# A change to a kernel

A Trainium2 kernel in Tile for eight cores. Each change is traced through the code before it is run; then its result is given, and at the end why.

## The inputs

From the reference program:

~~~python
kernel_name = 'mk_adj_resnorm_d4_adj_r2_1aa055'
~~~

The reference program's inputs, by name, type and shape, before any split over the cores:

~~~text
x: bfloat16 [8, 1024, 128]
adj: bfloat16 [8, 1024, 1024]
nodemask: bfloat16 [8, 1024]
L0_gnn_Wq: bfloat16 [128, 128]
L0_gnn_Wk: bfloat16 [128, 128]
L0_gnn_Wv: bfloat16 [128, 128]
L0_gnn_Wo: bfloat16 [128, 128]
L0_gnn_bo: bfloat16 [128]
L1_gnn_W_w: bfloat16 [128, 128]
L1_gnn_W_b: bfloat16 [128]
L1_gnn_a_w: bfloat16 [256]
L1_gnn_a_b: bfloat16 [1]
L2_gnn_W: bfloat16 [128, 128]
L2_gnn_bW: bfloat16 [128]
L2_gnn_wai: bfloat16 [1, 128]
L2_gnn_bai: bfloat16 [1]
L2_gnn_waj: bfloat16 [1, 128]
L2_gnn_baj: bfloat16 [1]
L3_gnn_W: bfloat16 [128, 128]
L3_gnn_b: bfloat16 [128]
~~~

## The kernel

This version passes the check below.

~~~python
import contextlib
import concourse.bass as bass
from concourse import mybir
from concourse.libnrt import PhysicalAddress, get_dma_mask_from_physical, logical_to_physical_core_id
from concourse.masks import make_identity
BF = mybir.dt.bfloat16
F32 = mybir.dt.float32
ACT = mybir.ActivationFunctionType
OP = mybir.AluOpType
PSUM = bass.MemoryType.PSUM
EPS = 1e-5
def input_shard_spec():
    ax = ("core_a", "core_b", "hbm")
    return {
        "x": (ax, None, None),
        "adj": (ax, None, None),
        "nodemask": (ax, None),
    }
def kernel(tc, ins, outs):
    nc = tc.nc
    out = outs[0]
    NB = 8
    pe, dve, act, pool = nc.tensor, nc.vector, nc.scalar, nc.gpsimd
    QBS = [(0, 1), (1, 2), (3, 2), (5, 2), (7, 1)]
    with contextlib.ExitStack() as es:
        cst = es.enter_context(tc.tile_pool(name="cst", bufs=1))
        big = es.enter_context(tc.tile_pool(name="big", bufs=1))
        wk = es.enter_context(tc.tile_pool(name="wk", bufs=2))
        sm = es.enter_context(tc.tile_pool(name="sm", bufs=4))
        ep = es.enter_context(tc.tile_pool(name="ep", bufs=9))
        pp = es.enter_context(tc.tile_pool(name="pp", bufs=9))
        psM = es.enter_context(tc.tile_pool(name="psM", bufs=1, space=PSUM))
        psA = es.enter_context(tc.tile_pool(name="psA", bufs=1, space=PSUM))
        ms = contextlib.ExitStack()
        ms.enter_context(tc.manual_schedule())
        x_nat = big.tile([128, NB, 128], BF, name="x_nat")
        nc.sync.dma_start(x_nat[:], ins["x"][0, :, :].rearrange("(p b) f -> p b f", b=NB))
        wn = [big.tile([128, 128], BF, name=f"wn{i}") for i in range(7)]
        wnames = ["L0_gnn_Wq", "L0_gnn_Wk", "L0_gnn_Wv", "L0_gnn_Wo", "L1_gnn_W_w", "L2_gnn_W", "L3_gnn_W"]
        act.dma_start(wn[1][:], ins[wnames[1]][:, :])
        act.dma_start(wn[0][:], ins[wnames[0]][:, :])
        act.preload_act_table_set("natural_log_exp_and_others")
        ident = cst.tile([128, 128], BF, name="ident")
        make_identity(nc, ident[:])
        cen = cst.tile([128, 128], BF, name="cen")
        pool.tensor_scalar(cen[:], ident[:], 1.0 / 128.0, None, op0=OP.subtract)
        av = ins["adj"][0, :, :].rearrange("(p b) j -> p b j", b=NB)
        an = [None] * NB
        for b0, nb in [(0, 1)]:
            t = big.tile([128, nb, 1024], BF, name=f"an{b0}")
            nc.sync.dma_start(t[:], av[:, b0:b0 + nb, :])
            for i in range(nb):
                an[b0 + i] = t[:, i, :]
        nc.sync.dma_start(wn[2][:], ins[wnames[2]][:, :])
        for b0, nb in [(1, 2), (3, 2), (5, 3)]:
            t = big.tile([128, nb, 1024], BF, name=f"an{b0}")
            nc.sync.dma_start(t[:], av[:, b0:b0 + nb, :])
            for i in range(nb):
                an[b0 + i] = t[:, i, :]
        for i in range(3, 7):
            nc.sync.dma_start(wn[i][:], ins[wnames[i]][:, :])
        cols = cst.tile([128, 8], BF, name="cols")
        nc.sync.dma_start(cols[:, 0:1], ins["L1_gnn_a_w"][128:256].unsqueeze(1))
        nc.sync.dma_start(cols[:, 1:2], ins["L2_gnn_wai"][0, :].unsqueeze(1))
        nc.sync.dma_start(cols[:, 2:3], ins["L2_gnn_waj"][0, :].unsqueeze(1))
        nc.sync.dma_start(cols[:, 3:4], ins["L2_gnn_bW"][:].unsqueeze(1))
        nc.sync.dma_start(cols[:, 4:5], ins["L2_gnn_bai"][:].partition_broadcast(128))
        nc.sync.dma_start(cols[:, 5:6], ins["L2_gnn_baj"][:].partition_broadcast(128))
        rows = cst.tile([1, 4, 128], BF, name="rows")
        for i, n in enumerate(["L0_gnn_bo", "L1_gnn_W_b", "L2_gnn_bW", "L3_gnn_b"]):
            nc.sync.dma_start(rows[:, i, :], ins[n][:].unsqueeze(0))
        pid = nc.sync.partition_id()
        nmask = cst.tile([128, NB], BF, name="nmask")
        nc.sync.dma_start(nmask[:], ins["nodemask"][0, :].rearrange("(p b) -> p b", b=NB))
        ones1 = cst.tile([1, 128], BF, name="ones1")
        dve.memset(ones1[:], 1.0)
        epst = cst.tile([128, 2], F32, name="epst")
        dve.memset(epst[:, 0:1], EPS)
        dve.memset(epst[:, 1:2], 1.0 + 1e-8)
        hmb = cst.tile([128, 8, 256], BF, name="hmb")
        hm = cst.tile([128, 8], F32, name="hm")
        dve.memset(hm[:], 1.0)
        pool.affine_select(out=hm[:], in_=hm[:], pattern=[[-16, 8]], compare_op=OP.is_ge, fill=0.0, base=0, channel_multiplier=1)
        pool.affine_select(out=hm[:], in_=hm[:], pattern=[[16, 8]], compare_op=OP.is_ge, fill=0.0, base=15, channel_multiplier=-1)
        dve.tensor_copy(hmb[:], hm[:].unsqueeze(2).to_broadcast([128, 8, 256]))
        wrm = cst.tile([128, 512], BF, name="wrm")
        dve.memset(wrm[:], 0.0)
        xT = [big.tile([128, 512], BF, name=f"xT{i}") for i in range(2)]
        wT = [big.tile([128, 132], BF, name=f"wT{i}") for i in range(7)]
        wqk = big.tile([128, 2, 128], BF, name="wqk")
        kT = [big.tile([128, 512], BF, name=f"kT{i}") for i in range(2)]
        qmp = tc.alloc_tile_pool(name="qmp", bufs=1)
        qm = [qmp.tile([128, 8, 128 * nb], BF, name=f"qm{i}") for i, (b0, nb) in enumerate(QBS)]
        vp = [big.tile([128, 4, 8, 17], BF, name=f"vp{i}") for i in range(2)]
        AT = big.tile([128, NB, 1024], BF, name="AT")
        WT = big.tile([128, NB, 1024], BF, name="WT")
        MT = big.tile([128, NB, 1024], BF, name="MT")
        hs = big.tile([128, NB, 129], F32, name="hs")
        y1 = big.tile([128, NB, 128], BF, name="y1")
        x1b = big.tile([128, NB, 128], F32, name="x1b")
        g1 = big.tile([128, NB, 130], BF, name="g1")
        bias_bc = cst.tile([128, 2, 128], F32, name="bias_bc")
        wTa = big.tile([128, 4, 132], BF, name="wTa")
        rowc = cst.tile([1, 3, 132], BF, name="rowc")
        def tr(ps_ap, in_ap):
            pe.transpose(ps_ap, in_ap, ident[:])
        def xTb(b):
            return xT[b // 4][:, (b % 4) * 128:(b % 4 + 1) * 128]
        def kTb(b):
            return kT[b // 4][:, (b % 4) * 128:(b % 4 + 1) * 128]
        psS = tc.alloc_tile_pool(name="psS", bufs=3, space=PSUM)
        pwm = psS.tile([128, 512], F32, name="pwm", tag="s")
        for _ in range(7):
            pe.matmul(pwm[:], lhsT=wrm[:, 0:128], rhs=wrm[:], start=True, stop=True)
        pw = psM.tile([128, 2, 128], BF, name="pw", tag="m")
        tr(pw[:, 0, :], wn[1][:])
        tr(pw[:, 1, :], wn[0][:])
        px0 = psA.tile([128, 4, 128], BF, name="px0", tag="acc")
        for b in range(4):
            tr(px0[:, b, :], x_nat[:, b, :])
        dve.tensor_copy(wqk[:], pw[:])
        dve.tensor_copy(xT[0][:, 0:128], px0[:, 0, :])
        act.copy(xT[0][:, 128:512], px0[:, 1:4, :].rearrange("p b f -> p (b f)"))
        pq = psM.tile([128, 128], F32, name="pq", tag="m")
        pe.matmul(pq[:], lhsT=wqk[:, 1, :], rhs=xTb(0), start=True, stop=True)
        pk = psS.tile([128, 512], F32, name="pk", tag="s")
        pe.matmul(pk[:, 0:128], lhsT=wqk[:, 0, :], rhs=xTb(0), start=True, stop=True)
        qs0 = wk.tile([128, 256], BF, name="qs0", tag="qs")
        dve.tensor_copy(qs0[:, 0:128], pq[:])
        act.copy(kT[0][:, 0:128], pk[:, 0:128])
        for h in range(2):
            dve.tensor_tensor(out=qm[0][:, 4 * h:4 * h + 4, :], in0=hmb[:, 4 * h:4 * h + 4, 0:128], in1=qs0[:, 0:128].unsqueeze(1).to_broadcast([128, 4, 128]), op=OP.mult)
        pe.matmul(pk[:, 128:512], lhsT=wqk[:, 0, :], rhs=xT[0][:, 128:512], start=True, stop=True)
        act.copy(kT[0][:, 128:512], pk[:, 128:512])
        px1 = psS.tile([128, 4, 128], BF, name="px1", tag="s")
        for b in range(4):
            tr(px1[:, b, :], x_nat[:, 4 + b, :])
        dve.tensor_copy(xT[1][:], px1[:].rearrange("p b f -> p (b f)"))
        def at_block(b):
            pt = psM.tile([128, 8, 128], BF, name="pt", tag="m")
            for c in range(8):
                tr(pt[:, c, :], an[b][:, c:1024:8])
            yield
            dst = AT[:, :, b * 128:(b + 1) * 128]
            dve.tensor_copy(dst, pt[:])
            dve.tensor_scalar(WT[:, :, b * 128:(b + 1) * 128], dst, 1e-6, None, op0=OP.add)
            yield
            yield
            dve.tensor_scalar(MT[:, :, b * 128:(b + 1) * 128], dst, 0.0, None, op0=OP.is_gt)
            yield
        def q_block(qi):
            b0, nb = QBS[qi]
            pq = psM.tile([128, 256], F32, name="pq", tag="m")
            for i in range(nb):
                pe.matmul(pq[:, i * 128:(i + 1) * 128], lhsT=wqk[:, 1, :], rhs=xTb(b0 + i), start=True, stop=True)
            yield
            qs = wk.tile([128, 256], BF, name="qs", tag="qs")
            dve.tensor_copy(qs[:, 0:128 * nb], pq[:, 0:128 * nb])
            yield
            yield
            dve.tensor_tensor(out=qm[qi][:], in0=hmb[:, :, 0:128 * nb], in1=qs[:, 0:128 * nb].unsqueeze(1).to_broadcast([128, 8, 128 * nb]), op=OP.mult)
            yield
        def k_half1():
            pk = psM.tile([128, 512], F32, name="pk", tag="m")
            pe.matmul(pk[:], lhsT=wqk[:, 0, :], rhs=xT[1][:], start=True, stop=True)
            yield
            dve.tensor_copy(kT[1][:], pk[:])
            yield
        def v_half(hf):
            if hf == 0:
                pw = psM.tile([128, 128], BF, name="pw", tag="m")
                tr(pw[:], wn[2][:])
                yield
                dve.tensor_copy(wT[2][:, 0:128], pw[:])
                yield
            pool.memset(vp[hf][:, :, :, 16:17], 1.0)
            pv = psM.tile([128, 4, 128], F32, name="pv", tag="m")
            for b in range(4):
                pe.matmul(pv[:, b, :], lhsT=xT[hf][:, b * 128:(b + 1) * 128], rhs=wT[2][:, 0:128], start=True, stop=True)
            yield
            dve.tensor_copy(vp[hf][:, :, :, 0:16], pv[:].rearrange("p b (h d) -> p b h d", d=16))
            yield
        wai_bc = cst.tile([128, 128], BF, name="wai_bc")
        bw_bc = cst.tile([128, 128], BF, name="bw_bc")
        wsum = cst.tile([128, 1], BF, name="wsum")
        va = cst.tile([128, 128], BF, name="va")
        cab = cst.tile([128, 2], F32, name="cab")
        def weights_a():
            pw2 = psM.tile([128, 4, 128], F32, name="pw2", tag="m")
            for i in range(4):
                pe.matmul(pw2[:, i, :], lhsT=wn[3 + i][:], rhs=(cen if i < 3 else ident)[:], start=True, stop=True)
            yield
            dve.tensor_copy(wTa[:, :, 0:128], pw2[:])
            pool.tensor_copy(wai_bc[:], cols[:, 1:2].to_broadcast([128, 128]))
            pool.tensor_copy(bw_bc[:], cols[:, 3:4].to_broadcast([128, 128]))
            pool.tensor_tensor(out=wsum[:], in0=cols[:, 1:2], in1=cols[:, 2:3], op=OP.add)
            rsum = cst.tile([1, 3], F32, name="rsum")
            dve.tensor_reduce(out=rsum[:], in_=rows[:, 0:3, :], axis=mybir.AxisListType.X, op=OP.add)
            pool.tensor_scalar(rsum[:], rsum[:], 1.0 / 128.0, None, op0=OP.mult)
            pool.memset(rowc[:], 0.0)
            for i in range(3):
                pool.tensor_scalar(rowc[:, i, 0:128], rows[:, i, :], rsum[:, i:i + 1], None, op0=OP.subtract)
            yield
        def weights_b():
            pr = psM.tile([128, 136], F32, name="pr", tag="m")
            pe.matmul(pr[:, 132:133], lhsT=wn[4][:], rhs=cols[:, 0:1], start=True, stop=True)
            pe.matmul(pr[:, 133:134], lhsT=wn[5][:], rhs=cols[:, 2:3], start=True, stop=True)
            pe.matmul(pr[:, 0:128], lhsT=wn[5][:], rhs=wai_bc[:], start=True, stop=True)
            pe.matmul(pr[:, 128:129], lhsT=bw_bc[:], rhs=wsum[:], start=True, stop=True)
            yield
            dve.tensor_copy(wTa[:, 1:3, 128], pr[:, 132:134])
            dve.tensor_copy(va[:], pr[:, 0:128])
            dve.tensor_copy(cab[:, 0:1], pr[:, 128:129])
            pool.tensor_tensor(out=cab[:, 1:2], in0=cols[:, 4:5], in1=cols[:, 5:6], op=OP.add)
            pool.tensor_tensor(out=cab[:, 1:2], in0=cab[:, 1:2], in1=cab[:, 0:1], op=OP.add)
            pool.tensor_scalar(cab[:, 1:2], cab[:, 1:2], -0.8, None, op0=OP.mult)
            pool.memset(g1[:, :, 129:130], 1.0)
            yield
            pb = psM.tile([128, 2, 128], F32, name="pb", tag="m")
            pe.matmul(pb[:, 0, :], lhsT=ones1[:], rhs=rowc[:, 1, 0:128], start=True, stop=True)
            pe.matmul(pb[:, 1, :], lhsT=ones1[:], rhs=rows[:, 3, :], start=True, stop=True)
            yield
            dve.tensor_copy(bias_bc[:], pb[:])
            yield
        st1 = cst.tile([128, NB, 6], F32, name="st1")
        rs1 = cst.tile([128, NB], F32, name="rs1")
        ef = cst.tile([128, NB], F32, name="ef")
        def post0(qi, acc):
            b0, nb = QBS[qi]
            bs = slice(b0, b0 + nb)
            r = sm.tile([128, 2, 8], F32, name="r", tag="r")
            dve.reciprocal(r[:, 0:nb, :], acc[:, 0:nb, :, 16])
            at = wk.tile([128, 2, 8, 16], BF, name="at", tag="at")
            dve.tensor_tensor(
                out=at[:, 0:nb].rearrange("p a h d -> p (a h) d"), in0=acc[:, 0:nb, :, 0:16].rearrange("p a h d -> p (a h) d"),
                in1=r[:, 0:nb].rearrange("p a h -> p (a h)").unsqueeze(2).to_broadcast([128, nb * 8, 16]), op=OP.mult)
            yield
            pt2 = psM.tile([128, 2, 128], BF, name="pt2", tag="m")
            for i in range(nb):
                tr(pt2[:, i, :], at[:, i, :, :].rearrange("p h d -> p (h d)"))
            yield
            atT = wk.tile([128, 2, 128], BF, name="atT", tag="atT")
            dve.tensor_copy(atT[:, 0:nb], pt2[:, 0:nb])
            yield
            po = psM.tile([128, 2, 128], F32, name="po", tag="m")
            for i in range(nb):
                pe.matmul(po[:, i, :], lhsT=xTb(b0 + i), rhs=cen[:], start=True, stop=False)
                pe.matmul(po[:, i, :], lhsT=ones1[:], rhs=rowc[:, 0, 0:128], start=False, stop=False)
                pe.matmul(po[:, i, :], lhsT=atT[:, i, :], rhs=wTa[:, 0, 0:128], start=False, stop=True)
            yield
            dve.tensor_copy(y1[:, bs, :], po[:, 0:nb])
            yield
            pt3 = psM.tile([128, 2, 128], BF, name="pt3", tag="m")
            for i in range(nb):
                tr(pt3[:, i, :], y1[:, b0 + i, :])
            yield
            yT = wk.tile([128, 2, 128], BF, name="yT", tag="yT")
            dve.tensor_copy(yT[:, 0:nb], pt3[:, 0:nb])
            mv = sm.tile([128, 2, 2], F32, name="mv", tag="mv")
            for i in range(nb):
                dve.bn_stats(out=st1[:, b0 + i, :], in_=y1[:, b0 + i, :])
            for i in range(nb):
                dve.bn_aggr(out=mv[:, i, :], in_=st1[:, b0 + i, :])
            yield
            ph = psM.tile([128, 2, 129], F32, name="ph", tag="m")
            for i in range(nb):
                pe.matmul(ph[:, i, :], lhsT=yT[:, i, :], rhs=wTa[:, 1, 0:129], start=True, stop=True)
            yield
            last = qi == len(QBS) - 1
            if not last:
                dve.tensor_copy(hs[:, bs, :], ph[:, 0:nb])
                src = hs[:, bs, :]
            else:
                src = ph
            yield
            if not last:
                yield
                yield
            act.activation(rs1[:, bs], mv[:, 0:nb, 1], ACT.Ln, bias=epst[:, 0:1])
            act.activation(rs1[:, bs], rs1[:, bs], ACT.Exp, scale=-0.5)
            for i in range(nb):
                act.activation(ef[:, b0 + i:b0 + i + 1], src[:, i, 128:129], ACT.Exp, scale=rs1[:, b0 + i:b0 + i + 1])
            for i in range(nb):
                b = b0 + i
                pool.tensor_scalar(x1b[:, b, :], y1[:, b, :], rs1[:, b:b + 1], None, op0=OP.mult)
                pool.tensor_tensor(out=x1b[:, b, :], in0=x1b[:, b, :], in1=bias_bc[:, 0, :], op=OP.add)
            yield
            if not last:
                yield
                yield
            for i in range(nb):
                b = b0 + i
                dve.tensor_scalar(g1[:, b, 0:128], src[:, i, 0:128], rs1[:, b:b + 1], ef[:, b:b + 1], op0=OP.mult, op1=OP.mult)
            (pool if not last else act).__getattribute__("tensor_copy" if not last else "copy")(g1[:, bs, 128], ef[:, bs])
            yield
        units = []
        for qi, (b0, nb) in enumerate(QBS):
            for kt in range(8):
                for g in range(nb):
                    units.append((qi, b0, nb, kt, g))
        NU = len(units)
        sc, pt_, accs = {}, {}, {}
        def emit_qk(u):
            qi, b0, nb, kt, g = units[u]
            nh = 8 // nb
            s = psS.tile([128, nh, 128 * nb], F32, name="s", tag="s")
            for w in range(2):
                hh = nh // 2
                pe.matmul(s[:, hh * w:hh * (w + 1), :], lhsT=kTb(kt), rhs=qm[qi][:, g * nh + hh * w:g * nh + hh * (w + 1), :], start=True, stop=True)
            sc[u] = s
        def emit_exp(u):
            qi, b0, nb, kt, g = units[u]
            nh = 8 // nb
            e = ep.tile([128, nh, 128 * nb], BF, name="e", tag="e")
            act.activation(e[:], sc.pop(u)[:], ACT.Exp, scale=0.25)
            pt_[u] = e
        def emit_wt(u, eng):
            qi, b0, nb, kt, g = units[u]
            nh = 8 // nb
            e = pt_[u]
            p = pp.tile([128, nh, 128 * nb], BF, name="p", tag="p")
            eng.tensor_tensor(
                out=p[:], in0=e[:],
                in1=WT[:, kt, b0 * 128:(b0 + nb) * 128].unsqueeze(1).to_broadcast([128, nh, 128 * nb]), op=OP.mult)
            pt_[u] = p
        def emit_av(u):
            qi, b0, nb, kt, g = units[u]
            nh = 8 // nb
            if kt == 0 and g == 0:
                accs[qi] = psA.tile([128, 2, 8, 17], F32, name="acc", tag="acc")
            acc = accs[qi]
            p = pt_.pop(u)
            for hh in range(nh):
                for i in range(nb):
                    pe.matmul(
                        acc[:, i, g * nh + hh, :], lhsT=p[:, hh, i * 128:(i + 1) * 128],
                        rhs=vp[kt // 4][:, kt % 4, g * nh + hh, :],
                        start=(kt == 0 and g == 0 and hh == 0 and i == 0), stop=(kt == 7), skip_group_check=True)
        bg = [at_block(0), k_half1(), q_block(1), v_half(0), v_half(1), at_block(1), at_block(2)]
        more = {8: [lambda: q_block(2), lambda: at_block(3), lambda: at_block(4), weights_a, weights_b],
                25: [lambda: q_block(3), lambda: at_block(5), lambda: at_block(6)],
                41: [lambda: q_block(4), lambda: at_block(7)]}
        def step_bg():
            while bg:
                try:
                    next(bg[0])
                    return
                except StopIteration:
                    bg.pop(0)
        ALAG = 6
        for u in range(3):
            emit_qk(u)
        step_bg()
        step_bg()
        step_bg()
        for u in range(NU + ALAG):
            if u < NU:
                emit_exp(u)
            if u and u + 2 < NU:
                emit_qk(u + 2)
            if u in more:
                bg.extend(f() for f in more[u])
            step_bg()
            if 0 <= u - 1 < NU:
                emit_wt(u - 1, pool if (u % 3 == 1 and 8 < u < NU - 6) else dve)
            step_bg()
            if u < 8:
                step_bg()
            if 0 <= u - ALAG < NU:
                ua = u - ALAG
                emit_av(ua)
                qi, b0, nb, kt, g = units[ua]
                if kt == 7 and g == nb - 1 and qi < len(QBS) - 1:
                    pg_ = post0(qi, accs[qi])
                    next(pg_)
                    bg.insert((1 if bg else 0) if qi else len(bg), pg_)
        while bg:
            step_bg()
        ms.close()
        psS.release()
        psL = es.enter_context(tc.tile_pool(name="psL", bufs=1, space=PSUM))
        ini = cst.tile([1, 2, 130], BF, name="ini")
        dve.memset(ini[:], 0.0)
        dve.memset(ini[:, :, 128:129], 1e-30)
        def new_acc(name, init):
            t = [psL.tile([128, 2, 130], F32, name=f"{name}{g}", tag=f"pa{g}") for g in range(4)]
            for g in range(4):
                pe.matmul(t[g][:], lhsT=ones1[:], rhs=init, start=True, stop=False, skip_group_check=True)
            return t
        def agg(pa, c, w, lhs, rhs, stop):
            for b in range(8):
                pe.matmul(pa[b // 2][:, b % 2, 0:w], lhsT=lhs(c, b), rhs=rhs, start=False, stop=stop, skip_group_check=True)
        zin = cst.tile([1, 2, 130], BF, name="zin")
        dve.memset(zin[:], 0.0)
        def ATb(c, b):
            return AT[:, c, b * 128:(b + 1) * 128]
        pa = new_acc("pa", zin[:])
        for _ in post0(len(QBS) - 1, accs[len(QBS) - 1]):
            pass
        for c in range(8):
            agg(pa, c, 130, ATb, g1[:, c, :], c == 7)
        x2 = big.tile([128, NB, 128], BF, name="x2")
        y2 = big.tile([128, NB, 128], BF, name="y2")
        g2 = big.tile([128, NB, 130], BF, name="g2")
        dis = cst.tile([128, NB], F32, name="dis")
        G = big.tile([128, 1024], BF, name="G")
        Fp = cst.tile([128, NB], F32, name="Fp")
        H = cst.tile([128, NB], F32, name="H")
        rd1 = cst.tile([128, NB], F32, name="rd1")
        ss2 = cst.tile([128, NB], F32, name="ss2")
        rs2 = cst.tile([128, NB], F32, name="rs2")
        db = big.tile([128, NB, 128], F32, name="db")
        x2T = big.tile([128, NB, 128], BF, name="x2T")
        def square(src, acc_):
            junk = wk.tile([128, 128], BF, name="junk", tag="junk", bufs=4)
            act.activation(junk[:], src, ACT.Square, accum_out=acc_)
        for g in range(4):
            bs = slice(2 * g, 2 * g + 2)
            dve.reciprocal(rd1[:, bs], pa[g][:, :, 128])
            for b in (2 * g, 2 * g + 1):
                dve.scalar_tensor_tensor(out=y2[:, b, :], in0=pa[g][:, b % 2, 0:128], scalar=rd1[:, b:b + 1], in1=x1b[:, b, :], op0=OP.mult, op1=OP.add)
                square(y2[:, b, :], ss2[:, b:b + 1])
            act.activation(rs2[:, bs], ss2[:, bs], ACT.Ln, scale=1.0 / 128.0, bias=epst[:, 0:1])
            act.activation(rs2[:, bs], rs2[:, bs], ACT.Exp, scale=-0.5)
            for b in (2 * g, 2 * g + 1):
                dve.tensor_scalar(x2[:, b, :], y2[:, b, :], rs2[:, b:b + 1], None, op0=OP.mult)
            pt = psL.tile([128, 2, 128], BF, name="pt", tag=f"x{g % 2}")
            for i in range(2):
                tr(pt[:, i, :], x2[:, 2 * g + i, :])
            dve.tensor_copy(x2T[:, bs, :], pt[:])
            if g % 2:
                pg = psA.tile([128, 512], F32, name="pg", tag="acc")
                pe.matmul(pg[:], lhsT=va[:], rhs=x2T[:, 2 * g - 2:2 * g + 2, :], start=True, stop=True)
                act.activation(G[:, (g // 2) * 512:(g // 2 + 1) * 512], pg[:], ACT.Exp, scale=-0.8, bias=cab[:, 1:2])
            pz = psM.tile([128, 2, 129], F32, name="pz", tag="m")
            for i in range(2):
                pe.matmul(pz[:, i, :], lhsT=ones1[:], rhs=rowc[:, 2, 0:129], start=True, stop=False)
                pe.matmul(pz[:, i, :], lhsT=x2T[:, 2 * g + i, :], rhs=wTa[:, 2, 0:129], start=False, stop=True)
            act.activation(Fp[:, bs], pz[:, :, 128], ACT.Exp, scale=0.2)
            act.activation(H[:, bs], pz[:, :, 128], ACT.Exp, scale=0.8)
            act.activation(g2[:, 2 * g, 0:128], pz[:, 0, 0:128], ACT.Copy, scale=Fp[:, 2 * g:2 * g + 1])
            dve.tensor_scalar(g2[:, 2 * g + 1, 0:128], pz[:, 1, 0:128], Fp[:, 2 * g + 1:2 * g + 2], None, op0=OP.mult)
            pool.tensor_copy(g2[:, bs, 128], Fp[:, bs])
        nH = cst.tile([128, NB], F32, name="nH")
        g2h = big.tile([128, NB, 130], BF, name="g2h")
        RELU = {1: pool, 2: dve, 4: pool, 5: dve, 7: dve}
        for c in RELU:
            pool.tensor_scalar(nH[:, c:c + 1], H[:, c:c + 1], -1.0, None, op0=OP.mult)
        for c in RELU:
            pool.tensor_scalar(g2h[:, c, 0:129], g2[:, c, 0:129], H[:, c:c + 1], None, op0=OP.mult)
        pa2 = new_acc("pb", ini[:])
        for c in range(8):
            t2 = ep.tile([128, 1024], BF, name="t2", tag="e")
            if c in RELU:
                act.activation(t2[:], G[:], ACT.Relu, bias=nH[:, c:c + 1])
            else:
                dve.tensor_scalar(t2[:], G[:], H[:, c:c + 1], None, op0=OP.max)
            p2 = pp.tile([128, 1024], BF, name="p2", tag="p")
            RELU.get(c, dve).tensor_tensor(out=p2[:], in0=t2[:], in1=MT[:, c, :], op=OP.mult)
            if c in RELU:
                agg(pa2, c, 129, lambda c, b: MT[:, c, b * 128:(b + 1) * 128], g2h[:, c, 0:129], False)
            agg(pa2, c, 129, lambda c, b: p2[:, b * 128:(b + 1) * 128], g2[:, c, 0:129], c == 7)
        for g in range(4):
            bs = slice(2 * g, 2 * g + 2)
            act.activation(dis[:, bs], pa[g][:, :, 129], ACT.Ln, bias=epst[:, 1:2])
        act.activation(dis[:], dis[:], ACT.Exp, scale=-0.5)
        for b in range(NB):
            pool.tensor_scalar(db[:, b, :], bias_bc[:, 1, :], dis[:, b:b + 1], None, op0=OP.mult)
        x3 = big.tile([128, NB, 128], BF, name="x3")
        y3 = big.tile([128, NB, 128], BF, name="y3")
        g3 = big.tile([128, NB, 128], BF, name="g3")
        ss3 = cst.tile([128, NB], F32, name="ss3")
        rs3 = cst.tile([128, NB], F32, name="rs3")
        rd3 = cst.tile([128, NB], F32, name="rd3")
        dr3 = cst.tile([128, NB], F32, name="dr3")
        mdis = cst.tile([128, NB], F32, name="mdis")
        y3T = big.tile([128, NB, 128], BF, name="y3T")
        pool.tensor_tensor(out=mdis[:], in0=dis[:], in1=nmask[:], op=OP.mult)
        for g in range(4):
            bs = slice(2 * g, 2 * g + 2)
            dve.reciprocal(rd3[:, bs], pa2[g][:, :, 128])
            for b in (2 * g, 2 * g + 1):
                dve.scalar_tensor_tensor(out=y3[:, b, :], in0=pa2[g][:, b % 2, 0:128], scalar=rd3[:, b:b + 1], in1=x2[:, b, :], op0=OP.mult, op1=OP.add)
                square(y3[:, b, :], ss3[:, b:b + 1])
            pt = psL.tile([128, 2, 128], BF, name="pt", tag=f"x{g % 2}")
            for i in range(2):
                tr(pt[:, i, :], y3[:, 2 * g + i, :])
            act.copy(y3T[:, bs, :], pt[:])
            act.activation(rs3[:, bs], ss3[:, bs], ACT.Ln, scale=1.0 / 128.0, bias=epst[:, 0:1])
            act.activation(rs3[:, bs], rs3[:, bs], ACT.Exp, scale=-0.5)
            pz = (psM if g % 2 else psA).tile([128, 2, 128], F32, name="pz", tag="m" if g % 2 else "acc")
            for i in range(2):
                pe.matmul(pz[:, i, :], lhsT=y3T[:, 2 * g + i, :], rhs=wTa[:, 3, 0:128], start=True, stop=True)
            dve.tensor_tensor(out=dr3[:, bs], in0=dis[:, bs], in1=rs3[:, bs], op=OP.mult)
            for b in (2 * g, 2 * g + 1):
                dve.scalar_tensor_tensor(out=g3[:, b, :], in0=pz[:, b % 2, :], scalar=dr3[:, b:b + 1], in1=db[:, b, :], op0=OP.mult, op1=OP.add)
                pool.tensor_scalar(x3[:, b, :], y3[:, b, :], rs3[:, b:b + 1], None, op0=OP.mult)
        x4 = [big.tile([128, 2, 128], BF, name=f"x4{g}") for g in range(4)]
        qmp.release()
        evp = es.enter_context(tc.tile_pool(name="evp", bufs=1))
        ev = [evp.tile([128, 7, 256], BF, name=f"ev{g}") for g in range(4)]
        ov = out[:, :, :].rearrange("r (p b) f -> p r (b f)", b=NB)
        y4 = big.tile([128, NB, 128], BF, name="y4")
        st4 = cst.tile([128, NB, 6], F32, name="st4")
        mv4 = cst.tile([128, NB, 2], F32, name="mv4")
        rs4 = cst.tile([128, NB], F32, name="rs4")
        with tc.collective(replica_groups=[list(range(8))], shared_outs=[e[:] for e in ev], sems=4) as cc:
            pa3 = new_acc("pc", zin[:])
            for c in range(8):
                agg(pa3, c, 128, ATb, g3[:, c, :], False)
                pe.matmul(pa3[c // 2][:, c % 2, 0:128], lhsT=ident[:], rhs=g3[:, c, :], start=False, stop=(c == 7), skip_group_check=True)
            for g in range(4):
                bs = slice(2 * g, 2 * g + 2)
                for b in (2 * g, 2 * g + 1):
                    rl = wk.tile([128, 128], BF, name="rl", tag="rl", bufs=4)
                    act.activation(rl[:], pa3[g][:, b % 2, 0:128], ACT.Relu, scale=mdis[:, b:b + 1])
                    dve.tensor_tensor(out=y4[:, b, :], in0=rl[:], in1=x3[:, b, :], op=OP.add)
                    dve.bn_stats(out=st4[:, b, :], in_=y4[:, b, :])
                    dve.bn_aggr(out=mv4[:, b, :], in_=st4[:, b, :])
                act.activation(rs4[:, bs], mv4[:, bs, 1], ACT.Ln, bias=epst[:, 0:1])
                act.activation(rs4[:, bs], rs4[:, bs], ACT.Exp, scale=-0.5)
                for b in (2 * g, 2 * g + 1):
                    dve.tensor_scalar(x4[g][:, b % 2, :], y4[:, b, :], mv4[:, b, 0:1], rs4[:, b:b + 1], op0=OP.subtract, op1=OP.mult)
                for arm in tc.SwitchCoreId([mybir.EngineType.Pool], n=128):
                    rank = arm.logical % 8
                    phys = [logical_to_physical_core_id(arm.logical - rank + q, arm.node_id_4, trn_type="TRN2") for q in range(8)]
                    masks = [get_dma_mask_from_physical(phys[q], phys[0]) for q in range(8)]
                    if rank:
                        pa_ = PhysicalAddress.from_phys(phys[0])
                        cc.remote_dma(ev[g][:, rank - 1, :], x4[g][:].rearrange("p b f -> p (b f)"), remote_sem=cc.sems[g],
                                      pid=pa_.pnc, routing_id=pa_.rid, dma_engine_mask=masks[rank])
                    else:
                        if g == 0:
                            cc.wait_entry_barrier(synchronizes=[])
                        cc.wait_inc(cc.sems[g], sum(bin(m).count("1") for m in masks[1:]), acquire=[ev[g][:]])
                with tc.If(pid == 0):
                    nc.sync.dma_start(ov[:, 0, g * 256:(g + 1) * 256], x4[g][:].rearrange("p b f -> p (b f)"))
                    nc.sync.dma_start(ov[:, 1:8, g * 256:(g + 1) * 256], ev[g][:])
~~~

## The check

Each version is built for the chip and then run in the instruction-level simulator with its race detector on. The run must end, and the outputs must be finite and agree with the reference within bounds. A version can fail by a data race, a semaphore race, a deadlock, NaN or inf, wrong values, a read of memory that it has not written, or a refusal by the build. The simulator fills memory that was never written with NaN and refuses most reads of bytes that still belong to an earlier tile. Tile gives a tile its slot at its first write; tiles of one tag take their slots in the order in which the code first writes them, while other ready work may be reordered; a deadlock over slots is found when the kernel is built.

## Change 1, to the kernel above

~~~diff
--- before.py
+++ after.py
@@ -21,7 +21,7 @@
     out = outs[0]
     NB = 8
     pe, dve, act, pool = nc.tensor, nc.vector, nc.scalar, nc.gpsimd
-    QBS = [(0, 1), (1, 2), (3, 2), (5, 2), (7, 1)]
+    QBS = [(0, 1), (1, 1), (2, 2), (4, 2), (6, 2)]
     with contextlib.ExitStack() as es:
         cst = es.enter_context(tc.tile_pool(name="cst", bufs=1))
         big = es.enter_context(tc.tile_pool(name="big", bufs=1))
@@ -30,6 +30,18 @@
         ep = es.enter_context(tc.tile_pool(name="ep", bufs=9))
         pp = es.enter_context(tc.tile_pool(name="pp", bufs=9))
         psM = es.enter_context(tc.tile_pool(name="psM", bufs=1, space=PSUM))
+        mbank = psM.tile([128, 2, 256], F32, name="mbank", tag="m")
+        turn = [0]
+        def half(shape, dt):
+            turn[0] ^= 1
+            v = mbank[:, turn[0], :]
+            n = 1
+            for d in shape[1:]:
+                n *= d
+            if dt is not F32:
+                v = v.bitcast(dt)
+            v = v[:, 0:n]
+            return v.rearrange("p (a b) -> p a b", b=shape[2]) if len(shape) == 3 else v
         psA = es.enter_context(tc.tile_pool(name="psA", bufs=1, space=PSUM))
         ms = contextlib.ExitStack()
         ms.enter_context(tc.manual_schedule())
@@ -112,7 +124,7 @@
         pwm = psS.tile([128, 512], F32, name="pwm", tag="s")
         for _ in range(7):
             pe.matmul(pwm[:], lhsT=wrm[:, 0:128], rhs=wrm[:], start=True, stop=True)
-        pw = psM.tile([128, 2, 128], BF, name="pw", tag="m")
+        pw = half([128, 2, 128], BF)
         tr(pw[:, 0, :], wn[1][:])
         tr(pw[:, 1, :], wn[0][:])
         px0 = psA.tile([128, 4, 128], BF, name="px0", tag="acc")
@@ -121,7 +133,7 @@
         dve.tensor_copy(wqk[:], pw[:])
         dve.tensor_copy(xT[0][:, 0:128], px0[:, 0, :])
         act.copy(xT[0][:, 128:512], px0[:, 1:4, :].rearrange("p b f -> p (b f)"))
-        pq = psM.tile([128, 128], F32, name="pq", tag="m")
+        pq = half([128, 128], F32)
         pe.matmul(pq[:], lhsT=wqk[:, 1, :], rhs=xTb(0), start=True, stop=True)
         pk = psS.tile([128, 512], F32, name="pk", tag="s")
         pe.matmul(pk[:, 0:128], lhsT=wqk[:, 0, :], rhs=xTb(0), start=True, stop=True)
@@ -136,21 +148,24 @@
         for b in range(4):
             tr(px1[:, b, :], x_nat[:, 4 + b, :])
         dve.tensor_copy(xT[1][:], px1[:].rearrange("p b f -> p (b f)"))
-        def at_block(b):
-            pt = psM.tile([128, 8, 128], BF, name="pt", tag="m")
-            for c in range(8):
-                tr(pt[:, c, :], an[b][:, c:1024:8])
-            yield
-            dst = AT[:, :, b * 128:(b + 1) * 128]
-            dve.tensor_copy(dst, pt[:])
-            dve.tensor_scalar(WT[:, :, b * 128:(b + 1) * 128], dst, 1e-6, None, op0=OP.add)
-            yield
-            yield
-            dve.tensor_scalar(MT[:, :, b * 128:(b + 1) * 128], dst, 0.0, None, op0=OP.is_gt)
-            yield
+        def at_block(b, eng=None):
+            for hf in range(2):
+                pt = half([128, 4, 128], BF)
+                for c in range(4):
+                    tr(pt[:, c, :], an[b][:, 4 * hf + c:1024:8])
+                yield
+                dve.tensor_copy(AT[:, 4 * hf:4 * hf + 4, b * 128:(b + 1) * 128], pt[:])
+                if hf:
+                    dve.tensor_scalar(WT[:, :, b * 128:(b + 1) * 128], AT[:, :, b * 128:(b + 1) * 128], 1e-6, None, op0=OP.add)
+                yield
+            if eng is None:
+                yield
+            (eng or dve).tensor_scalar(MT[:, :, b * 128:(b + 1) * 128], AT[:, :, b * 128:(b + 1) * 128], 0.0, None, op0=OP.is_gt)
+            if eng is None:
+                yield
         def q_block(qi):
             b0, nb = QBS[qi]
-            pq = psM.tile([128, 256], F32, name="pq", tag="m")
+            pq = half([128, 256], F32)
             for i in range(nb):
                 pe.matmul(pq[:, i * 128:(i + 1) * 128], lhsT=wqk[:, 1, :], rhs=xTb(b0 + i), start=True, stop=True)
             yield
@@ -161,24 +176,27 @@
             dve.tensor_tensor(out=qm[qi][:], in0=hmb[:, :, 0:128 * nb], in1=qs[:, 0:128 * nb].unsqueeze(1).to_broadcast([128, 8, 128 * nb]), op=OP.mult)
             yield
         def k_half1():
-            pk = psM.tile([128, 512], F32, name="pk", tag="m")
-            pe.matmul(pk[:], lhsT=wqk[:, 0, :], rhs=xT[1][:], start=True, stop=True)
-            yield
-            dve.tensor_copy(kT[1][:], pk[:])
-            yield
-        def v_half(hf):
-            if hf == 0:
-                pw = psM.tile([128, 128], BF, name="pw", tag="m")
+            for hf in range(2):
+                pk = half([128, 256], F32)
+                pe.matmul(pk[:], lhsT=wqk[:, 0, :], rhs=xT[1][:, hf * 256:(hf + 1) * 256], start=True, stop=True)
+                yield
+                dve.tensor_copy(kT[1][:, hf * 256:(hf + 1) * 256], pk[:])
+                yield
+        def v_quarter(q):
+            if q == 0:
+                pool.memset(vp[0][:, :, :, 16:17], 1.0)
+                pool.memset(vp[1][:, :, :, 16:17], 1.0)
+                pw = half([128, 128], BF)
                 tr(pw[:], wn[2][:])
                 yield
                 dve.tensor_copy(wT[2][:, 0:128], pw[:])
                 yield
-            pool.memset(vp[hf][:, :, :, 16:17], 1.0)
-            pv = psM.tile([128, 4, 128], F32, name="pv", tag="m")
-            for b in range(4):
-                pe.matmul(pv[:, b, :], lhsT=xT[hf][:, b * 128:(b + 1) * 128], rhs=wT[2][:, 0:128], start=True, stop=True)
-            yield
-            dve.tensor_copy(vp[hf][:, :, :, 0:16], pv[:].rearrange("p b (h d) -> p b h d", d=16))
+            hf, o = q // 2, 2 * (q % 2)
+            pv = half([128, 2, 128], F32)
+            for b in range(2):
+                pe.matmul(pv[:, b, :], lhsT=xT[hf][:, (o + b) * 128:(o + b + 1) * 128], rhs=wT[2][:, 0:128], start=True, stop=True)
+            yield
+            dve.tensor_copy(vp[hf][:, o:o + 2, :, 0:16], pv[:].rearrange("p b (h d) -> p b h d", d=16))
             yield
         wai_bc = cst.tile([128, 128], BF, name="wai_bc")
         bw_bc = cst.tile([128, 128], BF, name="bw_bc")
@@ -186,11 +204,14 @@
         va = cst.tile([128, 128], BF, name="va")
         cab = cst.tile([128, 2], F32, name="cab")
         def weights_a():
-            pw2 = psM.tile([128, 4, 128], F32, name="pw2", tag="m")
-            for i in range(4):
-                pe.matmul(pw2[:, i, :], lhsT=wn[3 + i][:], rhs=(cen if i < 3 else ident)[:], start=True, stop=True)
-            yield
-            dve.tensor_copy(wTa[:, :, 0:128], pw2[:])
+            for o in (0, 2):
+                pw2 = half([128, 2, 128], F32)
+                for i in range(2):
+                    pe.matmul(pw2[:, i, :], lhsT=wn[3 + o + i][:], rhs=(cen if o + i < 3 else ident)[:], start=True, stop=True)
+                yield
+                dve.tensor_copy(wTa[:, o:o + 2, 0:128], pw2[:])
+                if not o:
+                    yield
             pool.tensor_copy(wai_bc[:], cols[:, 1:2].to_broadcast([128, 128]))
             pool.tensor_copy(bw_bc[:], cols[:, 3:4].to_broadcast([128, 128]))
             pool.tensor_tensor(out=wsum[:], in0=cols[:, 1:2], in1=cols[:, 2:3], op=OP.add)
@@ -202,7 +223,7 @@
                 pool.tensor_scalar(rowc[:, i, 0:128], rows[:, i, :], rsum[:, i:i + 1], None, op0=OP.subtract)
             yield
         def weights_b():
-            pr = psM.tile([128, 136], F32, name="pr", tag="m")
+            pr = half([128, 136], F32)
             pe.matmul(pr[:, 132:133], lhsT=wn[4][:], rhs=cols[:, 0:1], start=True, stop=True)
             pe.matmul(pr[:, 133:134], lhsT=wn[5][:], rhs=cols[:, 2:3], start=True, stop=True)
             pe.matmul(pr[:, 0:128], lhsT=wn[5][:], rhs=wai_bc[:], start=True, stop=True)
@@ -216,7 +237,7 @@
             pool.tensor_scalar(cab[:, 1:2], cab[:, 1:2], -0.8, None, op0=OP.mult)
             pool.memset(g1[:, :, 129:130], 1.0)
             yield
-            pb = psM.tile([128, 2, 128], F32, name="pb", tag="m")
+            pb = half([128, 2, 128], F32)
             pe.matmul(pb[:, 0, :], lhsT=ones1[:], rhs=rowc[:, 1, 0:128], start=True, stop=True)
             pe.matmul(pb[:, 1, :], lhsT=ones1[:], rhs=rows[:, 3, :], start=True, stop=True)
             yield
@@ -235,14 +256,15 @@
                 out=at[:, 0:nb].rearrange("p a h d -> p (a h) d"), in0=acc[:, 0:nb, :, 0:16].rearrange("p a h d -> p (a h) d"),
                 in1=r[:, 0:nb].rearrange("p a h -> p (a h)").unsqueeze(2).to_broadcast([128, nb * 8, 16]), op=OP.mult)
             yield
-            pt2 = psM.tile([128, 2, 128], BF, name="pt2", tag="m")
+            yield
+            pt2 = half([128, 2, 128], BF)
             for i in range(nb):
                 tr(pt2[:, i, :], at[:, i, :, :].rearrange("p h d -> p (h d)"))
             yield
             atT = wk.tile([128, 2, 128], BF, name="atT", tag="atT")
             dve.tensor_copy(atT[:, 0:nb], pt2[:, 0:nb])
             yield
-            po = psM.tile([128, 2, 128], F32, name="po", tag="m")
+            po = half([128, 2, 128], F32)
             for i in range(nb):
                 pe.matmul(po[:, i, :], lhsT=xTb(b0 + i), rhs=cen[:], start=True, stop=False)
                 pe.matmul(po[:, i, :], lhsT=ones1[:], rhs=rowc[:, 0, 0:128], start=False, stop=False)
@@ -250,7 +272,7 @@
             yield
             dve.tensor_copy(y1[:, bs, :], po[:, 0:nb])
             yield
-            pt3 = psM.tile([128, 2, 128], BF, name="pt3", tag="m")
+            pt3 = half([128, 2, 128], BF)
             for i in range(nb):
                 tr(pt3[:, i, :], y1[:, b0 + i, :])
             yield
@@ -262,24 +284,24 @@
             for i in range(nb):
                 dve.bn_aggr(out=mv[:, i, :], in_=st1[:, b0 + i, :])
             yield
-            ph = psM.tile([128, 2, 129], F32, name="ph", tag="m")
-            for i in range(nb):
-                pe.matmul(ph[:, i, :], lhsT=yT[:, i, :], rhs=wTa[:, 1, 0:129], start=True, stop=True)
-            yield
             last = qi == len(QBS) - 1
-            if not last:
-                dve.tensor_copy(hs[:, bs, :], ph[:, 0:nb])
-                src = hs[:, bs, :]
-            else:
-                src = ph
-            yield
+            src = []
+            for i in range(nb):
+                ph = half([128, 129], F32)
+                pe.matmul(ph[:], lhsT=yT[:, i, :], rhs=wTa[:, 1, 0:129], start=True, stop=True)
+                src.append(ph[:])
+                if not last:
+                    yield
+                    dve.tensor_copy(hs[:, b0 + i, :], ph[:])
+                    src[i] = hs[:, b0 + i, :]
+                    yield
             if not last:
                 yield
                 yield
             act.activation(rs1[:, bs], mv[:, 0:nb, 1], ACT.Ln, bias=epst[:, 0:1])
             act.activation(rs1[:, bs], rs1[:, bs], ACT.Exp, scale=-0.5)
             for i in range(nb):
-                act.activation(ef[:, b0 + i:b0 + i + 1], src[:, i, 128:129], ACT.Exp, scale=rs1[:, b0 + i:b0 + i + 1])
+                act.activation(ef[:, b0 + i:b0 + i + 1], src[i][:, 128:129], ACT.Exp, scale=rs1[:, b0 + i:b0 + i + 1])
             for i in range(nb):
                 b = b0 + i
                 pool.tensor_scalar(x1b[:, b, :], y1[:, b, :], rs1[:, b:b + 1], None, op0=OP.mult)
@@ -290,7 +312,7 @@
                 yield
             for i in range(nb):
                 b = b0 + i
-                dve.tensor_scalar(g1[:, b, 0:128], src[:, i, 0:128], rs1[:, b:b + 1], ef[:, b:b + 1], op0=OP.mult, op1=OP.mult)
+                dve.tensor_scalar(g1[:, b, 0:128], src[i][:, 0:128], rs1[:, b:b + 1], ef[:, b:b + 1], op0=OP.mult, op1=OP.mult)
             (pool if not last else act).__getattribute__("tensor_copy" if not last else "copy")(g1[:, bs, 128], ef[:, bs])
             yield
         units = []
@@ -336,10 +358,10 @@
                         acc[:, i, g * nh + hh, :], lhsT=p[:, hh, i * 128:(i + 1) * 128],
                         rhs=vp[kt // 4][:, kt % 4, g * nh + hh, :],
                         start=(kt == 0 and g == 0 and hh == 0 and i == 0), stop=(kt == 7), skip_group_check=True)
-        bg = [at_block(0), k_half1(), q_block(1), v_half(0), v_half(1), at_block(1), at_block(2)]
-        more = {8: [lambda: q_block(2), lambda: at_block(3), lambda: at_block(4), weights_a, weights_b],
-                25: [lambda: q_block(3), lambda: at_block(5), lambda: at_block(6)],
-                41: [lambda: q_block(4), lambda: at_block(7)]}
+        bg = [at_block(0, pool), k_half1(), v_quarter(0), v_quarter(1), q_block(1), v_quarter(2), v_quarter(3), at_block(1, pool)]
+        more = {6: [lambda: q_block(2), lambda: at_block(2, pool), lambda: at_block(3, pool), weights_a, weights_b],
+                17: [lambda: q_block(3), lambda: at_block(4), lambda: at_block(5)],
+                33: [lambda: q_block(4), lambda: at_block(6), lambda: at_block(7)]}
         def step_bg():
             while bg:
                 try:
@@ -362,7 +384,7 @@
                 bg.extend(f() for f in more[u])
             step_bg()
             if 0 <= u - 1 < NU:
-                emit_wt(u - 1, pool if (u % 3 == 1 and 8 < u < NU - 6) else dve)
+                emit_wt(u - 1, pool if (u % 3 == 1 and 4 < u < NU - 6) else dve)
             step_bg()
             if u < 8:
                 step_bg()
@@ -432,14 +454,17 @@
                 pg = psA.tile([128, 512], F32, name="pg", tag="acc")
                 pe.matmul(pg[:], lhsT=va[:], rhs=x2T[:, 2 * g - 2:2 * g + 2, :], start=True, stop=True)
                 act.activation(G[:, (g // 2) * 512:(g // 2 + 1) * 512], pg[:], ACT.Exp, scale=-0.8, bias=cab[:, 1:2])
-            pz = psM.tile([128, 2, 129], F32, name="pz", tag="m")
             for i in range(2):
-                pe.matmul(pz[:, i, :], lhsT=ones1[:], rhs=rowc[:, 2, 0:129], start=True, stop=False)
-                pe.matmul(pz[:, i, :], lhsT=x2T[:, 2 * g + i, :], rhs=wTa[:, 2, 0:129], start=False, stop=True)
-            act.activation(Fp[:, bs], pz[:, :, 128], ACT.Exp, scale=0.2)
-            act.activation(H[:, bs], pz[:, :, 128], ACT.Exp, scale=0.8)
-            act.activation(g2[:, 2 * g, 0:128], pz[:, 0, 0:128], ACT.Copy, scale=Fp[:, 2 * g:2 * g + 1])
-            dve.tensor_scalar(g2[:, 2 * g + 1, 0:128], pz[:, 1, 0:128], Fp[:, 2 * g + 1:2 * g + 2], None, op0=OP.mult)
+                b = 2 * g + i
+                pz = half([128, 129], F32)
+                pe.matmul(pz[:], lhsT=ones1[:], rhs=rowc[:, 2, 0:129], start=True, stop=False)
+                pe.matmul(pz[:], lhsT=x2T[:, b, :], rhs=wTa[:, 2, 0:129], start=False, stop=True)
+                act.activation(Fp[:, b:b + 1], pz[:, 128:129], ACT.Exp, scale=0.2)
+                act.activation(H[:, b:b + 1], pz[:, 128:129], ACT.Exp, scale=0.8)
+                if i == 0:
+                    act.activation(g2[:, b, 0:128], pz[:, 0:128], ACT.Copy, scale=Fp[:, b:b + 1])
+                else:
+                    dve.tensor_scalar(g2[:, b, 0:128], pz[:, 0:128], Fp[:, b:b + 1], None, op0=OP.mult)
             pool.tensor_copy(g2[:, bs, 128], Fp[:, bs])
         nH = cst.tile([128, NB], F32, name="nH")
         g2h = big.tile([128, NB, 130], BF, name="g2h")
@@ -488,7 +513,7 @@
             act.copy(y3T[:, bs, :], pt[:])
             act.activation(rs3[:, bs], ss3[:, bs], ACT.Ln, scale=1.0 / 128.0, bias=epst[:, 0:1])
             act.activation(rs3[:, bs], rs3[:, bs], ACT.Exp, scale=-0.5)
-            pz = (psM if g % 2 else psA).tile([128, 2, 128], F32, name="pz", tag="m" if g % 2 else "acc")
+            pz = half([128, 2, 128], F32) if g % 2 else psA.tile([128, 2, 128], F32, name="pz", tag="acc")
             for i in range(2):
                 pe.matmul(pz[:, i, :], lhsT=y3T[:, 2 * g + i, :], rhs=wTa[:, 3, 0:128], start=True, stop=True)
             dve.tensor_tensor(out=dr3[:, bs], in0=dis[:, bs], in1=rs3[:, bs], op=OP.mult)
~~~

### Trace

1. The diff, hunk by hunk.
- `QBS` becomes (0,1),(1,1),(2,2),(4,2),(6,2): alters `qm` shapes, the `units` list and `post0` widths.
- `mbank`, one F32 PSUM tile [128,2,256] in pool psM, and `half()`, which alternates its two 1 KiB halves.
- `pw`, `pq` in the prologue: now halves.
- `at_block`: two half transposes, optional Pool `MT`; different number of yields.
- `k_half1` in two pieces; `v_half` becomes `v_quarter`; `q_block` takes a half.
- `weights_a` in two pieces; `weights_b` on halves.
- `post0`: one more yield, `ph` one block at a time, `src` a list.
- `bg`, `more` (now 6, 17, 33), Pool threshold `4 < u`.
- `pz` in the second and third layer loops on halves.

2. `half()` sizes. A half is 256 F32 = 1024 bytes. The largest F32 requests are [128,2,128] and [128,256], 256 elements each. The largest BF request is [128,4,128] = 512 elements = 1024 bytes. [128,2,129] would not fit, but `ph` and `pz` are now [128,129]. All fit.

3. Is any `psM.tile(... tag="m")` left that would wait for `mbank`? Every such allocation (pw, pq, pt, pk, pv, pw2, pr, pb, pt2, po, pt3, ph, both pz) appears replaced in the diff. Banks after `psS.release()` are psM 1 + psA 1 + psL 6 (pa0-3, x0, x1) = 8. Closed.

4. Can PE write one half while DVE or ACT reads the other half of the same bank? The Trainium skill's PSUM page makes that a collision by bank × quadrant, not by address. Both halves are views of the one tile `mbank`, and Tile orders accesses of two engines to one bank within a tensor. Every wait points backwards in program order, so this adds no cycle. Closed as to races.

5. Does a start=True in one half destroy an open sum in the other? The PSUM page says it clears the written bits of the whole bank but not the data. `po` runs start, middle, stop for i=0 and then for i=1, with no yield between. `pz` is start then stop. No group stays open across a yield, so data already complete survives. The last `post0` holds two `ph` results, one in each half, with no `half()` call between them and their reads. Closed.

6. Step counts, one per yield (the call that ends a generator continues into the next one):
- `at_block(b, pool)`: 4, `WT` written in the 4th. `at_block(b)`: 6, `WT` in the 4th.
- `k_half1`: 4. `v_quarter(0)`: 4; the others 2. `q_block`: 4, `qm` written in the 4th. `weights_a`: 4. `weights_b`: 4.
- `post0`, not last, after its first `next(pg_)`: empty 1, pt2 2, atT 3, po 4, y1 5, pt3 6, yT 7, then 2·nb for `ph`/`hs`, 2 empty, 1 activations, 2 empty, 1 `g1`. That is 13 + 2·nb: 15 for nb=1, 17 for nb=2.
Calls of `step_bg`: 3 before the loop, 3 per trip for u<8, then 2 per trip. Steps done at the start of trip u≥8: 27 + 2(u−8).

7. First trips. The initial list is at0 1-4, k_half1 5-8, vq0 9-12, vq1 13-14, q_block(1) 15-18, vq2 19-20, vq3 21-22, at1 23-26.
- `emit_wt(0)` at u=1 needs step 4; done at u=0.
- `emit_qk(4)` at u=2, 9 steps done, needs kT[1] block 4 from step 6.
- `emit_qk(8)` at u=6, 21 done, needs `qm[1]` from step 18.
- `emit_av(0)` at the end of u=6 needs `vp[0]` from step 12; `emit_av(4)` at u=10 needs step 20.
- `emit_wt(8)` at u=9 needs `WT` block 1 from step 26; 27 done after u=7.
All are met.

8. Middle trips. `more[6]` appends q_block(2) 27-30, at2 31-34, at3 35-38, weights_a 39-42, weights_b 43-46. Units 16 to 31 belong to qi=2. `emit_qk(16)` at u=14 has 39 done against 30. `emit_wt(16)` at u=17 has 46 done against 38. Both are met.
Unit 7 is accumulated at u=13, and `bg.insert(... if qi else len(bg), pg_)` appends post0(0) with qi=0: it takes steps 47-61, after the weights it reads. Closed for block 0.

9. Is `qm[3]` ready for unit 32? The units are 8 + 8 + 16 = 32 before qi=3, so `emit_qk(32)` is issued in trip u=30 by `if u and u + 2 < NU: emit_qk(u + 2)`, before that trip's first step. Steps done: 27 + 2·22 = 71.
`more[17]` appends q_block(3), at4, at5 at u=17, behind post0(0). Unit 15, the last of qi=1, is accumulated at u=21, ending with 55 steps done. Then bg = [post0(0), q_block(3), at4, at5], post0(0) still running. With qi=1 the insert index is 1, so post0(1) goes in front of q_block(3).
post0(1) takes 62-76, q_block(3) takes 77-80. `dve.tensor_tensor(out=qm[qi][:], ...)` for qi=3 is step 80, in trip u=34. The matmul with `rhs=qm[qi][:, ...]` for unit 32 is written at u=30, nine steps earlier.

10. Does anything else write `qm[3]` earlier? The prologue writes only `qm[0]`, and `q_block(3)` is created only in `more[17]`. Tile derives dependencies from program order, so the later write is ordered after the read (a WAR), never before it. The matmul of unit 32 reads bytes nobody has written.

11. A check of the count against the passing version: there q_block(3) ends at step 65, against `emit_qk(40)` at u=38 with 87 done. The same counting leaves the old order sound; the new failure comes from the shorter qi=1 (8 units instead of 16) together with the extra yields.

12. The same lag strikes `WT`: `emit_wt(32)` at u=33, after 78 steps, needs blocks 4 and 5; at4 writes `WT` at step 84 and at5 at step 90. This is a second unwritten read, met later than the first.

13. Remaining places: `src[i]` in `post0` is a 2-D view [128,129] for both branches; `g1[:, bs, 128]` and `ef[:, bs]` are two wide for the last block; `pz` readers index 2-D. These shapes agree.

14. Weighing: the certain fault on every schedule is the matmul of unit 32 reading `qm[3]` before its only writer in program order. The unwritten `WT` blocks follow. NaN from that memory would spread through the exponentials, but the read itself comes first. The forecast is a read of never-written memory.

Verdict before the run: it reads memory that it has not written, or goes out of bounds (chance of passing: 4 in 100).

### Result

The version read memory that it had not written, or went out of bounds.

~~~text
concourse.bass_interp.WorkerFailure: Worker process crashed during simulation: 1 (exit code 1), 2 (exit code 1), 3 (exit code 1), 4 (exit code 1), 5 (exit code 1), 6 (exit code 1), 7 (exit code 1), 8 (exit code 1)
Worker 1 raised RuntimeError: Attempt to read data for sbuf tensor qm3_200 (id: 37) accessed memory that's uninitialized
(The other workers' errors are in this exception's `raised`, and on stderr.)
~~~

## Trying a fix

Steps 9 and 10 found this fault: `qm3_200` in worker 1's message is `qm[3]`, read for unit 32 before its write at step 80. Step 12's `WT` reads share the cause, the insert index 1. Appending `post0` cures both and keeps the new blocks and halves.

~~~diff
--- before.py
+++ after.py
@@ -396,5 +396,5 @@
                     pg_ = post0(qi, accs[qi])
                     next(pg_)
-                    bg.insert((1 if bg else 0) if qi else len(bg), pg_)
+                    bg.append(pg_)
         while bg:
             step_bg()
~~~

q_block(3) now ends at step 65 against 71, `WT` blocks 4 and 5 at 69 and 75 against 78. post0(1) takes 78-92, q_block(4) ends at 96 against 103, `WT` blocks 6 and 7 at 100 and 106 against 110. The later posts end at 142 of 151, with at most two `at` tiles pending. The narrow margins and a fault hidden on the shared bank remain the risks. Chance of passing: 87 in 100.

The patched version passed the check.

The run confirms that `qm[3]` and the later `qm` and `WT` blocks are written before they are read, with halves, block widths and step counts kept; the patched version was not run on a chip. The append cures the order. It gives up only the early start of `post0(1)` to `post0(3)`, each now behind all queued work. The margins stay counted by hand: three steps for `WT` block 5, four for block 7.

## Why change 1 failed

The deciding rule is the check's: a matmul's read of unwritten bytes is refused. Tile takes dependencies from program order, so a writer emitted after its reader is made to wait for the read and cannot supply it.

Before the change, `post0(0)` ended at call 59 and the queue was empty when `q_block(3)` joined it in trip 25. The insert index 1 then had nothing urgent to overtake. On a chip (not run) the matmul would use whatever `qm[3]` held, so it is harmed too.

The trace in hindsight. Steps 9 and 10 decided it: 71 steps done in trip 30 against the only write at step 80. Step 13 is loose, since the third layer's `pz` is still read as `pz[:, b % 2, :]`, which its three-dimensional half allows.

The recounts agree: 26 initial steps, 15 and 17 for `post0`, and in step 11 call 65 against 87 for the passing version. The result settles that `qm[3]` is met first. Step 12's late `WT` writes were never reached by a run; by count they hold, and the patched version moves both ahead of `emit_wt(32)`. The shared-bank questions of steps 4 and 5 are supported by the patched version's pass only for the simulator.

To carry over. When a change alters block sizes, yields or the order of the queue in a hand-interleaved emission, recount for every block the step that writes each operand against the trip that first reads it, including generators inserted ahead in the queue.
